# A change to a kernel

A Trainium2 kernel in Tile for eight cores. Each change is traced through the code before it is run; then its result is given, and at the end why.

## The reference

~~~python
import numpy as np
import jax
import jax.numpy as jnp
def _softmax(x, axis=-1):
    return jax.nn.softmax(x, axis=axis)
def _gelu(x):
    return jax.nn.gelu(x, approximate=True)
def _silu(x):
    return jax.nn.silu(x)
def _sigmoid(x):
    return jax.nn.sigmoid(x)
def _layernorm(x, axis=-1, eps=1e-05):
    m = jnp.mean(x, axis=axis, keepdims=True)
    v = jnp.var(x, axis=axis, keepdims=True)
    return (x - m) / jnp.sqrt(v + eps)
def _scatter_add(tgt, idx, src, axis=0):
    return tgt.at[idx].add(src)
def _segment_sum(src, seg, n):
    return jax.ops.segment_sum(src, seg, n)
kernel_name = 'mk_flamingo_gated_d1_seqx_r2_99710b'
def setup_float32(seed: int=0):
    np.random.seed(seed)
    _w = jnp.asarray
    def _rec_inputs():
        import jax
        import jax.numpy as jnp
        _rk = jax.random.key(0)
        x = -0.000125 + 0.9999 * jax.random.normal(jax.random.fold_in(_rk, 1), (4, 2048, 512), jnp.float32)
        _lenS = 2048 - jax.random.randint(jax.random.fold_in(_rk, 7), (4,), 0, max(1, 2048 // 4) + 1, jnp.int32)
        _lenS2 = 77 - jax.random.randint(jax.random.fold_in(_rk, 8), (4,), 0, max(1, 77 // 4) + 1, jnp.int32)
        _ctx_1024P = jax.random.normal(jax.random.fold_in(_rk, 11), (4, 16, 512), jnp.float32)
        _ctx_1024c = jax.random.dirichlet(jax.random.fold_in(_rk, 511), 0.3 * jnp.ones((16,), jnp.float32), (4, 77))
        _ctx_1024t = jnp.einsum('bsk,bkd->bsd', _ctx_1024c, _ctx_1024P)
        _ctx_1024t = _ctx_1024t * jax.lax.rsqrt(jnp.mean(jnp.square(_ctx_1024t)) + 1e-12) * 0.953939
        ctx_1024 = 4.13588e-05 + 0.999923 * (_ctx_1024t + 0.3 * jax.random.normal(jax.random.fold_in(_rk, 611), (4, 77, 512), jnp.float32))
        _g = jax.random.normal(jax.random.fold_in(_rk, 9001), (2, 1), jnp.float32)
        _g = jnp.sign(_g) * jnp.maximum(jnp.abs(_g), 1.0) + (_g == 0) * 1.0
        g_xattn = _g[0]
        g_ffn = _g[1]
        return (x, ctx_1024, g_xattn, g_ffn)
    x, ctx_1024, g_xattn, g_ffn = _rec_inputs()
    def _L0_xattn_setup():
        import jax, jax.numpy as jnp
        import numpy as np
        key = jax.random.key(0)
        k1, k2 = jax.random.split(key)
        hidden_states = jax.random.normal(k1, (8, 2048, 512), dtype=jnp.float32)
        visual_hidden_state = jax.random.normal(k2, (8, 512, 512), dtype=jnp.float32)
        return {'hidden_states': hidden_states, 'visual_hidden_state': visual_hidden_state}
    _L0_xattn_all = _L0_xattn_setup()
    _L0_xattn_in = {k: v for k, v in _L0_xattn_all.items() if k in ()}
    del _L0_xattn_all
    def _L0_ffn_setup():
        import jax, jax.numpy as jnp
        import numpy as np
        ALPHA = 1.0
        key = jax.random.key(0)
        ks = jax.random.split(key, 7)
        B, S, IN, OUT = (8, 4096, 512, 512)
        RANK, DDIM, UDIM = (4, 100, 50)
        return {'hidden_states': jax.random.normal(ks[0], (B, S, IN), dtype=jnp.float32), 'W': jax.random.normal(ks[1], (OUT, IN), dtype=jnp.float32) * 0.02, 'b': jax.random.normal(ks[2], (OUT,), dtype=jnp.float32) * 0.02, 'lora_down': jax.random.normal(ks[3], (RANK, DDIM), dtype=jnp.float32) * 0.1, 'lora_up': jax.random.normal(ks[4], (UDIM, RANK), dtype=jnp.float32) * 0.1, 'down_aux': jax.random.normal(ks[5], (DDIM, IN), dtype=jnp.float32) * 0.03, 'up_aux': jax.random.normal(ks[6], (OUT, UDIM), dtype=jnp.float32) * 0.03}
    _L0_ffn_all = _L0_ffn_setup()
    _L0_ffn_in = {k: v for k, v in _L0_ffn_all.items() if k in ('W', 'b', 'lora_down', 'lora_up', 'down_aux', 'up_aux')}
    del _L0_ffn_all
    return {'x': x, 'ctx_1024': ctx_1024, 'g_xattn': g_xattn, 'g_ffn': g_ffn, 'L0_ffn_W': _L0_ffn_in['W'], 'L0_ffn_b': _L0_ffn_in['b'], 'L0_ffn_lora_down': _L0_ffn_in['lora_down'], 'L0_ffn_lora_up': _L0_ffn_in['lora_up'], 'L0_ffn_down_aux': _L0_ffn_in['down_aux'], 'L0_ffn_up_aux': _L0_ffn_in['up_aux']}
def reference_float32(x, ctx_1024, g_xattn, g_ffn, L0_ffn_W, L0_ffn_b, L0_ffn_lora_down, L0_ffn_lora_up, L0_ffn_down_aux, L0_ffn_up_aux):
    import jax
    import jax.numpy as jnp
    def _L0_xattn_ref(hidden_states, visual_hidden_state):
        import jax, jax.numpy as jnp
        import numpy as np
        fusion_scores = jnp.einsum('bsd,bvd->bsv', hidden_states, visual_hidden_state)
        fusion_probs = jax.nn.softmax(fusion_scores, axis=-1)
        fusion_output = jnp.einsum('bsv,bvd->bsd', fusion_probs, visual_hidden_state)
        return fusion_output
    def _L0_ffn_ref(hidden_states, W, b, lora_down, lora_up, down_aux, up_aux):
        import jax, jax.numpy as jnp
        import numpy as np
        ALPHA = 1.0
        lilora_weight = up_aux @ (lora_up @ (lora_down @ down_aux))
        base = jnp.einsum('bsi,oi->bso', hidden_states, W) + b
        delta = jnp.einsum('bsi,oi->bso', hidden_states, lilora_weight)
        return base + ALPHA * delta
    x = x + jnp.tanh(g_xattn[0]) * _L0_xattn_ref(_layernorm(x, axis=-1), ctx_1024)
    x = x + jnp.tanh(g_ffn[0]) * _L0_ffn_ref(_layernorm(x, axis=-1), L0_ffn_W, L0_ffn_b, L0_ffn_lora_down, L0_ffn_lora_up, L0_ffn_down_aux, L0_ffn_up_aux)
    return x
_drawn_inputs = setup_float32
def setup_float32(seed=0):
    import zlib
    import numpy as np
    out = dict(_drawn_inputs(seed))
    spreads = {}
    factors = {'L0_ffn_b': 4.324,
     'L0_ffn_lora_down': 3.111,
     'L0_ffn_lora_up': 3.38,
     'L0_ffn_down_aux': 3.202,
     'L0_ffn_up_aux': 3.347}
    for name, (base, spread) in spreads.items():
        noise = np.random.default_rng([zlib.crc32(name.encode()), seed]).standard_normal(out[name].shape)
        drawn = base * np.exp(spread * noise) if base else spread * noise
        out[name] = jnp.asarray(drawn.astype(out[name].dtype))
    for name, factor in factors.items():
        out[name] = (out[name] * factor).astype(out[name].dtype)
    return out
def setup_inputs():
    return {k: jnp.asarray(v).astype(jnp.bfloat16) for k, v in setup_float32(0).items()}
def reference(**inputs):
    out = reference_float32(**{k: v.astype(jnp.float32) for k, v in inputs.items()})
    return jax.tree.map(lambda v: v.astype(jnp.bfloat16), out)
~~~

## The kernel

This version passes the check below.

~~~python
from concourse import bass, mybir
from concourse.libnrt import PhysicalAddress, get_dma_mask_from_physical, logical_to_physical_core_id
AF = mybir.ActivationFunctionType
ALU = mybir.AluOpType
BF = mybir.dt.bfloat16
F32 = mybir.dt.float32
ET = mybir.EngineType
R, T, P, D, V = 8, 8, 128, 512, 77
VE = V + 2
EPS = 1e-5
ARMS = 128
UP = 72
def input_shard_spec():
    return {
        "x": (("core_a", "core_b"), "hbm", None),
        "ctx_1024": (("core_a", "core_b"), None, None),
    }
def kernel(tc, ins, outs):
    nc = tc.nc
    with (
        tc.sbuf_pool(name="const", bufs=1) as cp,
        tc.sbuf_pool(name="work", bufs=3) as wp,
        tc.psum_pool(name="ps", bufs=1) as pp,
        tc.manual_schedule(engines={ET.PE, ET.DVE, ET.Activation, ET.SP, ET.Pool}),
        nc.allow_non_contiguous_dma(reason="50x4 factor read transposed"),
    ):
        body(nc, tc, cp, wp, pp, ins, outs)
class Planner:
    HOP = {ET.PE: 0.21, ET.Activation: 0.20, ET.DVE: 0.20, ET.Pool: 0.2}
    OWN = {ET.PE: 0.0, ET.Activation: 0.14, ET.DVE: 0.12, ET.Pool: 0.1}
    def __init__(self):
        self.ops, self.writer, self.readers = [], {}, {}
    def load(self, buf, at):
        self.ops.append(dict(eng=None, dur=0.0, fn=None, deps=set(), at=at, due=None))
        self.writer[buf] = len(self.ops) - 1
        self.readers[buf] = []
    def either(self, ac, dv, fn, r=(), w=()):
        i = len(self.ops)
        on_dve = i in ON_DVE
        self.add(ET.DVE if on_dve else ET.Activation, dv if on_dve else ac, lambda: fn(on_dve), r=r, w=w)
        self.ops[i]["alt"] = {ET.Activation: ac, ET.DVE: dv}
    def add(self, eng, dur, fn, r=(), w=(), due=None, at=0.0):
        i, deps = len(self.ops), set()
        for b in r:
            if b in self.writer:
                deps.add(self.writer[b])
        for b in w:
            if b in self.writer:
                deps.add(self.writer[b])
            deps.update(self.readers.get(b, ()))
        deps.discard(i)
        self.ops.append(dict(eng=eng, dur=dur, fn=fn, deps=deps, at=at, due=due))
        for b in r:
            self.readers.setdefault(b, []).append(i)
        for b in w:
            self.writer[b], self.readers[b] = i, []
    def hop(self, a, b):
        if a["eng"] is None:
            return 0.0
        return self.OWN[b["eng"]] if a["eng"] == b["eng"] else self.HOP[b["eng"]]
    def emit(self, order, filler):
        if not order:
            order = [i for i, o in enumerate(self.ops) if o["eng"] is not None]
        for i in order:
            filler() if i < 0 else self.ops[i]["fn"]()
ON_DVE = {37, 50, 69, 70, 88, 114, 127, 166, 267}
ORDER = [
    20, -1, -1, -1, -1, -1, -1, -1, -1, -1, -1, -1, -1, -1, -1, -1, -1, -1, -1, -1, -1, 36, 21, 22, 30, 37, 31,
    -1, -1, 23, 38, 34, 25, 24, 26, 51, 39, 27, 35, 40, 28, 32, 29, 41, 43, 42, 57, 33, 44, 63, 54, 45, 64, 87,
    89, 46, 52, 58, 88, 55, 53, 60, 47, 90, 61, 48, 56, 113, 141, 75, 49, 62, 71, 91, 50, 72, 115, 65, 59, 76, 94,
    80, 77, 92, 116, 66, 95, 81, 93, 142, 102, 117, 118, 143, 96, 82, 69, 144, 97, 167, 83, 73, 84, 98, 74, 168,
    99, 78, 119, 114, 170, 67, 145, 100, 85, 171, 68, 101, 120, 169, 139, 70, 104, 129, 121, 107, 140, 79, 122,
    103, 108, 86, 105, 123, 146, 109, 219, 106, 111, 128, 124, 147, 110, 125, 148, 112, 149, 126, 165, 127, 155,
    150, 166, 130, 131, 133, 132, 151, 137, 191, 134, 220, 152, 221, 172, 135, 193, 153, 181, 136, 192, 157, 138,
    156, 222, 154, 163, 173, 194, 159, 223, 195, 196, 174, 160, 198, 245, 175, 158, 180, 197, 199, 161, 246, 176,
    200, 247, 162, 177, 248, 201, 164, 178, 217, 249, 179, 207, 202, 218, 203, 182, 183, 185, 184, 186, 204, 189,
    243, 224, 187, 205, 233, 225, 188, 244, 208, 226, 209, 190, 227, 206, 211, 215, 228, 212, 229, 213, 250, 230,
    214, 210, 251, 231, 259, 252, 235, 216, 253, 234, 232, 241, 237, 254, 238, 255, 239, 236, 240, 256, 258, 257,
    242, 260, 261, 263, 262, 264, 267, 265, 266, 268,
]
def body(nc, tc, sp, wp, pp, ins, outs):
    x = ins["x"].rearrange("b s d -> (b s) d").rearrange("(p t) d -> p t d", p=P)
    ctx = ins["ctx_1024"].rearrange("b s d -> (b s) d")
    out = outs[0].rearrange("b s d -> (b s) d").rearrange("(r p t) d -> p r t d", r=R, p=P)
    W = ins["L0_ffn_W"].rearrange("(c p) i -> p c i", p=P)
    upa = ins["L0_ffn_up_aux"].rearrange("(c p) u -> p c u", p=P)
    def sb(shape, dt, name):
        return sp.tile(shape, dt, name=name)
    every = sb([P, T, R, D], BF, "every")
    x_sb = [sb([P, n, D], BF, f"x_sb{i}") for i, n in enumerate((1, 1, 2, 4))]
    y_sb = [sb([P, D], BF, f"y{t}") for t in range(T)]
    W_sb = [sb([P, D], BF, f"w{c}") for c in range(4)]
    C = sb([VE, D], BF, "C")
    Cc = sb([V, D], BF, "Cc")
    ident = sb([P, P], BF, "ident")
    gx = sb([P, 2], BF, "gx")
    ld = sb([4, 100], BF, "ld")
    luT = sb([4, UP], BF, "luT")
    da = sb([100, D], BF, "da")
    ua = sb([P, 4, UP], BF, "ua")
    warm = sb([P, 256], BF, "warm")
    def xt(t):
        k, o = ((0, 0), (1, 0), (2, 0), (2, 1), (3, 0), (3, 1), (3, 2), (3, 3))[t]
        return x_sb[k][:, o]
    nc.scalar.preload_act_table_set("natural_log_exp_and_others")
    nc.vector.memset(luT[:, 50:UP], 0.0)
    nc.vector.memset(ua[:, :, 50:UP], 0.0)
    nc.vector.memset(ident[:], 1.0)
    nc.vector.memset(warm[:], 0.0)
    nc.vector.memset(C[64:VE, :], 0.0)
    nc.sync.dma_start(out=Cc[:], in_=ctx)
    nc.sync.dma_start(out=x_sb[0][:], in_=x[:, 0:1])
    nc.sync.dma_start(out=ld[:], in_=ins["L0_ffn_lora_down"][:, :])
    nc.sync.dma_start(out=da[:], in_=ins["L0_ffn_down_aux"][:, :])
    nc.sync.dma_start(out=ua[:, :, 0:50], in_=upa)
    for c in range(4):
        nc.sync.dma_start(out=W_sb[c][:], in_=W[:, c])
    nc.sync.dma_start(out=x_sb[1][:], in_=x[:, 1:2])
    nc.sync.dma_start(out=C[0:V, :], in_=ctx)
    nc.sync.dma_start(out=C[V + 1 : V + 2, :], in_=ins["L0_ffn_b"][:].unsqueeze(0))
    nc.sync.dma_start(out=x_sb[2][:], in_=x[:, 2:4])
    nc.sync.dma_start(out=x_sb[3][:], in_=x[:, 4:8])
    nc.gpsimd.dma_start(out=luT[:, 0:50], in_=ins["L0_ffn_lora_up"][:, :].rearrange("u r -> r u"))
    nc.gpsimd.dma_start(out=gx[:, 0:1], in_=ins["g_xattn"][:].unsqueeze(0).to_broadcast([P, 1]))
    nc.gpsimd.dma_start(out=gx[:, 1:2], in_=ins["g_ffn"][:].unsqueeze(0).to_broadcast([P, 1]))
    nc.gpsimd.affine_select(out=ident[:], in_=ident[:], pattern=[[-1, P]], compare_op=ALU.is_equal,
                            fill=0.0, base=0, channel_multiplier=1)
    eps = sb([P, 1], F32, "eps")
    nc.vector.memset(eps[:], EPS)
    cT = sb([P, 4, VE], BF, "cT")
    nc.vector.memset(cT[:, :, V : V + 1], 1.0)
    nc.vector.memset(cT[:, :, V + 1 : VE], 0.0)
    pl = Planner()
    for buf, at in (("Cc", 2.25), ("x0", 2.8), ("ld", 2.85), ("da", 3.5), ("ua", 3.85), ("w0", 4.35), ("w1", 4.75),
                    ("w2", 5.15), ("w3", 5.55), ("x1", 5.95), ("C", 6.25), ("x2", 7.2), ("x3", 7.2), ("x4", 8.8),
                    ("x5", 8.8), ("x6", 8.8), ("x7", 8.8), ("luT", 2.95), ("gx", 4.0), ("ident", 2.6)):
        pl.load(buf, at)
    bank = [pp.tile([P, D], F32, name=f"bank{k}") for k in range(8)]
    tp = bank[6][:].bitcast(BF).rearrange("p (k c q) -> p k c q", k=2, c=4)
    mp = bank[7][:].bitcast(BF)
    warm_ps = bank[0][:, 0:P]
    def filler():
        nc.tensor.matmul(warm_ps, lhsT=warm[:, 0:P], rhs=warm[:, 0:P], start=True, stop=True)
    NB = 4
    def rot(shape, dt, name, n=NB):
        return [sb(shape, dt, f"{name}_{k}") for k in range(n)]
    xT, E, pT, u = rot([P, 4, P], BF, "xT"), rot([P, V], BF, "E"), rot([VE, P], BF, "pT"), rot([P, D], F32, "u")
    PXa = sb([P, NB, VE], BF, "PX")
    PX = [PXa[:, k] for k in range(NB)]
    mv, b6 = rot([P, 2], F32, "mv"), rot([P, 6], F32, "b6")
    ln0, rs, nb, sm, v1, ln1, r2 = (rot([P, 1], F32, n) for n in ("ln0", "rs", "nb", "sm", "v1", "ln1", "r2"))
    pj = rot([P, V], F32, "pj")
    tg = sb([P, 2], F32, "tg")
    t1, t2 = tg[:, 0:1], tg[:, 1:2]
    WT = sb([P, 4, D], BF, "WT")
    WTc = WT[:].rearrange("p i (c q) -> p i c q", c=4)
    CW = sb([VE, D], BF, "CW")
    G = sb([V, V], BF, "G")
    A = sb([100, UP], BF, "A")
    M = sb([UP, D], BF, "M")
    uT = sb([UP, 4, P], BF, "uT")
    cb6, cmv, cc = sb([V, 6], F32, "cb6"), sb([V, 2], F32, "cmv"), sb([V, D], BF, "cc")
    ge = sb([P, 2], F32, "ge")
    def cp(dve, out, in_, scale=None):
        if dve:
            nc.vector.tensor_scalar_mul(out, in_, scale) if scale is not None else nc.vector.tensor_copy(out, in_)
        else:
            nc.scalar.mul(out, in_, scale) if scale is not None else nc.scalar.copy(out, in_)
    DV, AC, PEN = ET.DVE, ET.Activation, ET.PE
    DUE0, STEP = 9.0, 2.6
    def tile_front(t):
        k, q, Sb = t % NB, t % 2, 4 + t % 2
        kk = lambda n: f"{n}{k}"
        S = bank[Sb][:, 0:V]
        def f():
            for ic in range(4):
                nc.tensor.transpose(tp[:, q, ic, :], xt(t)[:, ic * P : (ic + 1) * P], ident[:])
        pl.add(PEN, 0.22, f, r=[f"x{t}", "ident"], w=["b6"])
        pl.either(0.48, 0.335, lambda v: cp(v, xT[k][:], tp[:, q]), r=["b6"], w=[kk("xT")])
        pl.add(DV, 0.60, lambda: nc.vector.bn_stats(b6[k][:], xt(t)), r=[f"x{t}"], w=[kk("b6")])
        pl.add(DV, 0.075, lambda: nc.vector.bn_aggr(mv[k][:], b6[k][:]), r=[kk("b6")], w=[kk("mv")])
        pl.add(DV, 0.07, lambda: nc.vector.tensor_scalar_mul(PX[k][:, V : V + 1], mv[k][:, 0:1], -1.0),
               r=[kk("mv")], w=[kk("pxm")])
        pl.add(AC, 0.19, lambda: nc.scalar.activation(out=ln0[k][:], in_=mv[k][:, 1:2], func=AF.Ln, bias=eps[:]),
               r=[kk("mv")], w=[kk("ln0")])
        pl.add(AC, 0.10, lambda: nc.scalar.activation(out=rs[k][:], in_=ln0[k][:], func=AF.Exp, scale=-0.5),
               r=[kk("ln0")], w=[kk("rs")])
        def f():
            for ic in range(4):
                nc.tensor.matmul(S, lhsT=xT[k][:, ic, :], rhs=cT[:, ic, 0:V], start=ic == 0, stop=ic == 3)
        pl.add(PEN, 0.14, f, r=[kk("xT"), "cT"], w=[f"b{Sb}"])
        pl.add(DV, 0.145, lambda: nc.vector.reduce_max(out=nb[k][:], in_=S, axis=mybir.AxisListType.X, negate=True),
               r=[f"b{Sb}"], w=[kk("nb")])
        pl.add(DV, 0.07, lambda: nc.vector.tensor_mul(nb[k][:], nb[k][:], rs[k][:]),
               r=[kk("nb"), kk("rs")], w=[kk("nb")])
        pl.add(AC, 0.40, lambda: nc.scalar.activation(out=E[k][:], in_=S, func=AF.Exp, scale=rs[k][:], bias=nb[k][:],
                                                      accum_out=sm[k][:]),
               r=[f"b{Sb}", kk("nb"), kk("rs")], w=[kk("E"), kk("sm")])
        pl.add(DV, 0.075, lambda: nc.vector.reciprocal(sm[k][:], sm[k][:]), r=[kk("sm")], w=[kk("sm")])
        pl.add(DV, 0.23, lambda: nc.vector.tensor_scalar(out=PX[k][:, 0:V], in0=E[k][:], scalar1=sm[k][:],
                                                         scalar2=t1, op0=ALU.mult, op1=ALU.mult),
               r=[kk("E"), kk("sm"), "tg"], w=[kk("px")])
        pts = mp[0:VE, q * P : (q + 1) * P]
        pl.add(PEN, 0.06, lambda: nc.tensor.transpose(pts, PX[k], ident[:]),
               r=[kk("px"), kk("pxm"), "pxt", "ident"], w=["b7"])
        pl.either(0.16, 0.14, lambda v: cp(v, pT[k][:], pts), r=["b7"], w=[kk("pT")])
    def tile_back(t):
        k, q, Sb, Zb, Ub = t % NB, t % 2, 4 + t % 2, t % 2, 2 + t % 2
        kk = lambda n: f"{n}{k}"
        S, Z, U = bank[Sb][:, 0:V], bank[Zb][:], bank[Ub][:]
        H = [slice(0, 256), slice(256, 512)] if t == 0 else [slice(0, 512)]
        zb = [f"b{Zb}", f"b{Zb}h"] if t == 0 else [f"b{Zb}"]
        if t == 0:
            z_open = []
            for c in range(4):
                def f(c=c):
                    for ic in range(4):
                        nc.tensor.matmul(Z.rearrange("p (c q) -> p c q", c=4)[:, c], lhsT=xT[k][:, ic, :],
                                         rhs=WTc[:, ic, c], start=not z_open, stop=False,
                                         skip_group_check=True)
                        z_open.append(c)
                pl.add(PEN, 0.22, f, r=[kk("xT"), f"WT{c}"], w=zb)
        else:
            def f():
                for ic in range(4):
                    nc.tensor.matmul(Z, lhsT=xT[k][:, ic, :], rhs=WT[:, ic, :], start=ic == 0, stop=False)
            pl.add(PEN, 0.86, f, r=[kk("xT"), "WT0", "WT1", "WT2", "WT3"], w=[f"b{Zb}", f"b{Zb}h"])
        pl.add(PEN, 0.22, lambda: nc.tensor.matmul(U, lhsT=ident[:], rhs=xt(t), start=True, stop=False),
               r=[f"x{t}", "ident"], w=[f"b{Ub}", f"b{Ub}h"])
        pl.add(PEN, 0.04, lambda: nc.tensor.matmul(S, lhsT=pT[k][0:V, :], rhs=G[:], start=False, stop=True,
                                                   skip_group_check=True),
               r=[kk("pT"), "G"], w=[f"b{Sb}"])
        pl.add(PEN, 0.22, lambda: nc.tensor.matmul(U, lhsT=pT[k][:], rhs=C[:], start=False, stop=True),
               r=[kk("pT"), "C"], w=[f"b{Ub}"])
        for h, sl in enumerate(H):
            pl.add(PEN, 0.22 / len(H), lambda sl=sl: nc.tensor.matmul(
                Z[:, sl], lhsT=pT[k][:], rhs=CW[:, sl], start=False, stop=True, skip_group_check=t == 0),
                r=[kk("pT"), f"CW{h}"] if t == 0 else [kk("pT"), "CW0", "CW1"], w=[zb[h]])
        pl.add(DV, 0.21, lambda: nc.vector.tensor_tensor_reduce(
            out=pj[k][:], in0=PX[k][:, 0:V], in1=S, scale=2.0 / D, scalar=mv[k][:, 1:2], op0=ALU.mult, op1=ALU.add,
            accum_out=v1[k][:]), r=[kk("px"), f"b{Sb}", kk("mv")], w=[kk("v1"), kk("pj")])
        pl.add(DV, 0.07, lambda: nc.vector.tensor_scalar_max(v1[k][:], v1[k][:], 0.0), r=[kk("v1")], w=[kk("v1")])
        pl.add(AC, 0.19, lambda: nc.scalar.activation(out=ln1[k][:], in_=v1[k][:], func=AF.Ln, bias=eps[:]),
               r=[kk("v1")], w=[kk("ln1")])
        pl.add(AC, 0.10, lambda: nc.scalar.activation(out=r2[k][:], in_=ln1[k][:], func=AF.Exp, scale=-0.5),
               r=[kk("ln1")], w=[kk("r2")])
        pl.either(0.48, 0.66, lambda v: cp(v, u[k][:], U), r=[f"b{Ub}"], w=[kk("u")])
        for h, sl in enumerate(H):
            pl.add(DV, 0.12 + 0.54 / len(H), lambda sl=sl: nc.vector.scalar_tensor_tensor(
                out=y_sb[t][:, sl], in0=Z[:, sl], scalar=r2[k][:], in1=u[k][:, sl], op0=ALU.mult, op1=ALU.add),
                r=[zb[h], kk("r2"), kk("u")], w=[f"y{t}{h}"], due=DUE0 + STEP * t - (0.5 if t == 0 and h == 0 else 0))
    pl.add(DV, 0.60, lambda: nc.vector.bn_stats(cb6[:], Cc[:]), r=["Cc"], w=["cb6"])
    pl.add(DV, 0.075, lambda: nc.vector.bn_aggr(cmv[:], cb6[:]), r=["cb6"], w=["cmv"])
    pl.add(DV, 0.26, lambda: nc.vector.tensor_scalar(out=cc[:], in0=Cc[:], scalar1=cmv[:, 0:1], scalar2=None,
                                                     op0=ALU.subtract), r=["Cc", "cmv"], w=["cc"])
    cTp = mp[:, 0 : 4 * (V + 1)].rearrange("p (c v) -> p c v", c=4)
    def f():
        for ic in range(4):
            nc.tensor.transpose(cTp[:, ic, 0:V], cc[:, ic * P : (ic + 1) * P], ident[0:V, 0:V])
    pl.add(PEN, 0.13, f, r=["cc", "ident"], w=["b7"])
    pl.either(0.31, 0.225, lambda v: cp(v, cT[:, :, 0:V], cTp[:, :, 0:V]), r=["b7"],
           w=["cT"])
    pl.add(AC, 0.1, lambda: nc.scalar.activation(out=ge[:], in_=gx[:], func=AF.Exp, scale=-2.0), r=["gx"], w=["ge"])
    pl.add(DV, 0.07, lambda: nc.vector.tensor_scalar(out=ge[:], in0=ge[:], scalar1=1e30, scalar2=1.0, op0=ALU.min,
                                                     op1=ALU.add), r=["ge"], w=["ge"])
    pl.add(DV, 0.08, lambda: nc.vector.reciprocal(ge[:], ge[:]), r=["ge"], w=["ge"])
    pl.add(DV, 0.07, lambda: nc.vector.tensor_scalar(out=tg[:], in0=ge[:], scalar1=2.0, scalar2=-1.0, op0=ALU.mult,
                                                     op1=ALU.add), r=["ge"], w=["tg"])
    pl.add(DV, 0.07, lambda: nc.vector.tensor_copy(PXa[:, :, V + 1 : VE],
                                                   t2.unsqueeze(1).to_broadcast([P, NB, 1])), r=["tg"], w=["pxt"])
    A_ps = bank[5][0:100, 0:UP]
    pl.add(PEN, 0.08, lambda: nc.tensor.matmul(A_ps, lhsT=ld[:], rhs=luT[:], start=True, stop=True),
           r=["ld", "luT"], w=["b5"])
    pl.either(0.1, 0.12, lambda v: cp(v, A[:], A_ps), r=["b5"], w=["A"])
    M_ps = bank[7][0:UP, :]
    pl.add(PEN, 0.22, lambda: nc.tensor.matmul(M_ps, lhsT=A[:], rhs=da[:], start=True, stop=True),
           r=["A", "da"], w=["b7"])
    pl.either(0.48, 0.66, lambda v: cp(v, M[:], M_ps), r=["b7"], w=["M"])
    uT_ps = bank[5][0:UP, 0:256].bitcast(BF).rearrange("p (c q) -> p c q", c=4)
    def f():
        for c in range(4):
            nc.tensor.transpose(uT_ps[:, c, :], ua[:, c, :], ident[:])
    pl.add(PEN, 0.22, f, r=["ua", "ident"], w=["b5"])
    pl.either(0.48, 0.335, lambda v: cp(v, uT[:], uT_ps), r=["b5"], w=["uT"])
    tile_front(0)
    for c, b in enumerate((2, 3, 1, 5)):
        wps = bank[b][:].rearrange("p (i q) -> p i q", i=4)
        def f(c=c, wps=wps):
            for ic in range(4):
                nc.tensor.matmul(wps[:, ic, :], lhsT=W_sb[c][:, ic * P : (ic + 1) * P], rhs=ident[:],
                                 start=ic == 0, stop=False, skip_group_check=True)
        pl.add(PEN, 0.22, f, r=[f"w{c}", "ident"], w=[f"b{b}", f"b{b}h"])
        def f(c=c, wps=wps):
            for ic in range(4):
                nc.tensor.matmul(wps[:, ic, :], lhsT=M[:, ic * P : (ic + 1) * P], rhs=uT[:, c, :],
                                 start=False, stop=True, skip_group_check=True)
        pl.add(PEN, 0.22, f, r=["M", "uT"], w=[f"b{b}", f"b{b}h"])
        pl.either(0.57, 0.66, lambda v, c=c, wps=wps: cp(v, WTc[:, :, c], wps, t2),
                  r=[f"b{b}", f"b{b}h", "tg"], w=[f"WT{c}"])
    G_ps = bank[0][0:V, 0:V]
    def f():
        for ic in range(4):
            nc.tensor.matmul(G_ps, lhsT=cT[:, ic, 0:V], rhs=cT[:, ic, 0:V], start=ic == 0, stop=ic == 3)
    pl.add(PEN, 0.14, f, r=["cT"], w=["b0"])
    pl.either(0.12, 0.14, lambda v: cp(v, G[:], G_ps, 0.5), r=["b0"], w=["G"])
    CW_ps = bank[3][0:VE, :]
    CW_v = CW_ps.rearrange("p (c q) -> p c q", c=4)
    cw_open = []
    for c in range(4):
        def f(c=c):
            for ic in range(4):
                nc.tensor.matmul(CW_v[:, c], lhsT=cT[:, ic, :], rhs=WTc[:, ic, c], start=not cw_open,
                                 stop=ic == 3, skip_group_check=True)
                cw_open.append(c)
        pl.add(PEN, 0.22, f, r=["cT", f"WT{c}"], w=["b3" if c < 2 else "b3h"])
    for h in range(2):
        sl = slice(256 * h, 256 * h + 256)
        pl.either(0.27, 0.335, lambda v, sl=sl: cp(v, CW[:, sl], CW_ps[:, sl]), r=[("b3", "b3h")[h]], w=[f"CW{h}"])
    for t in range(T):
        if t:
            tile_front(t)
        tile_back(t)
    pl.emit(ORDER, filler)
    gather(nc, tc, every, y_sb, out)
def pieces():
    near, far = (1, 4), (4, 8)
    todo = [(0, slice(0, 256), [near, far]), (0, slice(256, 512), [near, far]), (1, slice(0, D), [near, far])]
    todo += [(t, slice(0, D), [(1, 8)]) for t in range(2, T)]
    k, res = 0, []
    for t, cols, groups in todo:
        res.append((t, cols, [(a, b, k + i) for i, (a, b) in enumerate(groups)]))
        k += len(groups)
    return k, res
def gather(nc, tc, every, y_sb, out):
    n_sems, todo = pieces()
    with tc.collective(replica_groups=[list(range(R))], shared_outs=[every[:]], sems=n_sems) as cc_:
        for arm in tc.SwitchCoreId([ET.Pool, ET.SP], n=ARMS):
            rank = arm.logical % R
            def phys(r):
                return logical_to_physical_core_id(arm.logical - rank + r, arm.node_id_4, trn_type="TRN2")
            root = phys(0)
            if rank == 0:
                cc_.wait_entry_barrier(synchronizes=[every[:]])
                for t, cols, groups in todo:
                    nc.sync.dma_start(out=out[:, 0, t, cols], in_=y_sb[t][:, cols])
                    for a, b, k in groups:
                        n = sum(bin(get_dma_mask_from_physical(phys(r), root)).count("1") for r in range(a, b))
                        cc_.wait_inc(cc_.sems[k], n, acquire=[every[:, t, a:b, cols]])
                        nc.sync.dma_start(out=out[:, a:b, t, cols], in_=every[:, t, a:b, cols])
            else:
                pa = PhysicalAddress.from_phys(root, node_id=arm.node_id_4)
                mask = get_dma_mask_from_physical(phys(rank), root)
                for t, cols, groups in todo:
                    k = next(k for a, b, k in groups if a <= rank < b)
                    cc_.remote_dma(
                        every[:, t, rank, cols], y_sb[t][:, cols], remote_sem=cc_.sems[k],
                        pid=pa.pnc, routing_id=pa.rid, dma_engine_mask=mask,
                    )
~~~

## The check

Each version is built for the chip and then run in the instruction-level simulator with its race detector on. The run must end, and the outputs must be finite and agree with the reference within bounds. A version can fail by a data race, a semaphore race, a deadlock, NaN or inf, wrong values, a read of memory that it has not written, or a refusal by the build. The simulator fills memory that was never written with NaN and refuses most reads of bytes that still belong to an earlier tile. Tile gives a tile its slot at its first write; tiles of one tag take their slots in the order in which the code first writes them, while other ready work may be reordered; a deadlock over slots is found when the kernel is built.

## Change 1, to the kernel above

~~~diff
--- before.py
+++ after.py
@@ -10,6 +10,9 @@
 EPS = 1e-5
 ARMS = 128
 UP = 72
+SPLIT = 5
+Z0 = (0, 0)
+CWB = (3, 1)
 def input_shard_spec():
     return {
         "x": (("core_a", "core_b"), "hbm", None),
@@ -63,19 +66,19 @@
             order = [i for i, o in enumerate(self.ops) if o["eng"] is not None]
         for i in order:
             filler() if i < 0 else self.ops[i]["fn"]()
-ON_DVE = {37, 50, 69, 70, 88, 114, 127, 166, 267}
+ON_DVE = {37, 62, 114, 179, 192, 267}
 ORDER = [
-    20, -1, -1, -1, -1, -1, -1, -1, -1, -1, -1, -1, -1, -1, -1, -1, -1, -1, -1, -1, -1, 36, 21, 22, 30, 37, 31,
-    -1, -1, 23, 38, 34, 25, 24, 26, 51, 39, 27, 35, 40, 28, 32, 29, 41, 43, 42, 57, 33, 44, 63, 54, 45, 64, 87,
-    89, 46, 52, 58, 88, 55, 53, 60, 47, 90, 61, 48, 56, 113, 141, 75, 49, 62, 71, 91, 50, 72, 115, 65, 59, 76, 94,
-    80, 77, 92, 116, 66, 95, 81, 93, 142, 102, 117, 118, 143, 96, 82, 69, 144, 97, 167, 83, 73, 84, 98, 74, 168,
-    99, 78, 119, 114, 170, 67, 145, 100, 85, 171, 68, 101, 120, 169, 139, 70, 104, 129, 121, 107, 140, 79, 122,
-    103, 108, 86, 105, 123, 146, 109, 219, 106, 111, 128, 124, 147, 110, 125, 148, 112, 149, 126, 165, 127, 155,
-    150, 166, 130, 131, 133, 132, 151, 137, 191, 134, 220, 152, 221, 172, 135, 193, 153, 181, 136, 192, 157, 138,
-    156, 222, 154, 163, 173, 194, 159, 223, 195, 196, 174, 160, 198, 245, 175, 158, 180, 197, 199, 161, 246, 176,
-    200, 247, 162, 177, 248, 201, 164, 178, 217, 249, 179, 207, 202, 218, 203, 182, 183, 185, 184, 186, 204, 189,
-    243, 224, 187, 205, 233, 225, 188, 244, 208, 226, 209, 190, 227, 206, 211, 215, 228, 212, 229, 213, 250, 230,
-    214, 210, 251, 231, 259, 252, 235, 216, 253, 234, 232, 241, 237, 254, 238, 255, 239, 236, 240, 256, 258, 257,
+    20, -1, -1, -1, -1, -1, -1, -1, -1, -1, -1, -1, -1, -1, -1, -1, -1, -1, -1, -1, -1, 36, 21, 22, 30, 38, 31,
+    -1, -1, 23, 34, 25, 37, 24, 26, 51, 39, 27, 40, 35, 28, 43, 29, 41, 32, 44, 57, 42, 54, 33, 45, 60, 87, 46,
+    89, 52, 58, 88, 47, 61, 90, 48, 55, 53, 91, 63, 62, 49, 113, 64, 56, 75, 115, 71, 94, 92, 50, 65, 114, 93, 66,
+    59, 95, 193, 76, 72, 69, 77, 96, 67, 116, 80, 97, 68, 219, 103, 118, 120, 70, 98, 81, 73, 117, 84, 99, 74,
+    121, 78, 82, 141, 100, 79, 119, 129, 83, 101, 122, 139, 85, 104, 123, 105, 86, 140, 102, 107, 124, 142, 111,
+    108, 125, 245, 109, 106, 144, 165, 110, 143, 145, 194, 126, 146, 112, 166, 128, 196, 147, 127, 195, 148, 197,
+    167, 130, 149, 131, 191, 133, 168, 137, 132, 150, 134, 169, 151, 172, 135, 155, 192, 170, 152, 136, 181, 173,
+    171, 220, 153, 217, 138, 222, 156, 157, 218, 174, 221, 159, 154, 175, 160, 246, 223, 247, 161, 176, 248, 198,
+    177, 163, 158, 199, 178, 243, 162, 200, 249, 179, 207, 201, 164, 183, 182, 244, 202, 180, 185, 203, 189, 186,
+    187, 224, 204, 188, 184, 225, 205, 233, 226, 209, 190, 227, 208, 206, 215, 211, 228, 212, 229, 213, 250, 214,
+    230, 210, 251, 231, 259, 252, 235, 216, 253, 234, 232, 241, 237, 254, 238, 255, 239, 236, 240, 256, 258, 257,
     242, 260, 261, 263, 262, 264, 267, 265, 266, 268,
 ]
 def body(nc, tc, sp, wp, pp, ins, outs):
@@ -209,33 +212,33 @@
         kk = lambda n: f"{n}{k}"
         S, Z, U = bank[Sb][:, 0:V], bank[Zb][:], bank[Ub][:]
         H = [slice(0, 256), slice(256, 512)] if t == 0 else [slice(0, 512)]
-        zb = [f"b{Zb}", f"b{Zb}h"] if t == 0 else [f"b{Zb}"]
+        zk = Z0 if t == 0 else (Zb,)
         if t == 0:
-            z_open = []
+            z_open = set()
             for c in range(4):
                 def f(c=c):
                     for ic in range(4):
-                        nc.tensor.matmul(Z.rearrange("p (c q) -> p c q", c=4)[:, c], lhsT=xT[k][:, ic, :],
-                                         rhs=WTc[:, ic, c], start=not z_open, stop=False,
+                        nc.tensor.matmul(bank[Z0[c // 2]][:, c * P : (c + 1) * P], lhsT=xT[k][:, ic, :],
+                                         rhs=WTc[:, ic, c], start=Z0[c // 2] not in z_open, stop=False,
                                          skip_group_check=True)
-                        z_open.append(c)
-                pl.add(PEN, 0.22, f, r=[kk("xT"), f"WT{c}"], w=zb)
+                        z_open.add(Z0[c // 2])
+                pl.add(PEN, 0.22, f, r=[kk("xT"), f"WT{c}"], w=[f"b{Z0[c // 2]}"])
         else:
             def f():
                 for ic in range(4):
                     nc.tensor.matmul(Z, lhsT=xT[k][:, ic, :], rhs=WT[:, ic, :], start=ic == 0, stop=False)
-            pl.add(PEN, 0.86, f, r=[kk("xT"), "WT0", "WT1", "WT2", "WT3"], w=[f"b{Zb}", f"b{Zb}h"])
+            pl.add(PEN, 0.86, f, r=[kk("xT"), "WT0", "WT1", "WT2", "WT3"], w=[f"b{Zb}"])
         pl.add(PEN, 0.22, lambda: nc.tensor.matmul(U, lhsT=ident[:], rhs=xt(t), start=True, stop=False),
-               r=[f"x{t}", "ident"], w=[f"b{Ub}", f"b{Ub}h"])
+               r=[f"x{t}", "ident"], w=[f"b{Ub}"])
         pl.add(PEN, 0.04, lambda: nc.tensor.matmul(S, lhsT=pT[k][0:V, :], rhs=G[:], start=False, stop=True,
                                                    skip_group_check=True),
                r=[kk("pT"), "G"], w=[f"b{Sb}"])
         pl.add(PEN, 0.22, lambda: nc.tensor.matmul(U, lhsT=pT[k][:], rhs=C[:], start=False, stop=True),
                r=[kk("pT"), "C"], w=[f"b{Ub}"])
         for h, sl in enumerate(H):
-            pl.add(PEN, 0.22 / len(H), lambda sl=sl: nc.tensor.matmul(
-                Z[:, sl], lhsT=pT[k][:], rhs=CW[:, sl], start=False, stop=True, skip_group_check=t == 0),
-                r=[kk("pT"), f"CW{h}"] if t == 0 else [kk("pT"), "CW0", "CW1"], w=[zb[h]])
+            pl.add(PEN, 0.22 / len(H), lambda h=h, sl=sl: nc.tensor.matmul(
+                bank[zk[h]][:, sl], lhsT=pT[k][:], rhs=CW[:, sl], start=False, stop=True, skip_group_check=t == 0),
+                r=[kk("pT"), f"CW{h}"] if t == 0 else [kk("pT"), "CW0", "CW1"], w=[f"b{zk[h]}"])
         pl.add(DV, 0.21, lambda: nc.vector.tensor_tensor_reduce(
             out=pj[k][:], in0=PX[k][:, 0:V], in1=S, scale=2.0 / D, scalar=mv[k][:, 1:2], op0=ALU.mult, op1=ALU.add,
             accum_out=v1[k][:]), r=[kk("px"), f"b{Sb}", kk("mv")], w=[kk("v1"), kk("pj")])
@@ -246,9 +249,9 @@
                r=[kk("ln1")], w=[kk("r2")])
         pl.either(0.48, 0.66, lambda v: cp(v, u[k][:], U), r=[f"b{Ub}"], w=[kk("u")])
         for h, sl in enumerate(H):
-            pl.add(DV, 0.12 + 0.54 / len(H), lambda sl=sl: nc.vector.scalar_tensor_tensor(
-                out=y_sb[t][:, sl], in0=Z[:, sl], scalar=r2[k][:], in1=u[k][:, sl], op0=ALU.mult, op1=ALU.add),
-                r=[zb[h], kk("r2"), kk("u")], w=[f"y{t}{h}"], due=DUE0 + STEP * t - (0.5 if t == 0 and h == 0 else 0))
+            pl.add(DV, 0.12 + 0.54 / len(H), lambda h=h, sl=sl: nc.vector.scalar_tensor_tensor(
+                out=y_sb[t][:, sl], in0=bank[zk[h]][:, sl], scalar=r2[k][:], in1=u[k][:, sl], op0=ALU.mult, op1=ALU.add),
+                r=[f"b{zk[h]}", kk("r2"), kk("u")], w=[f"y{t}{h}"], due=DUE0 + STEP * t - (0.5 if t == 0 and h == 0 else 0))
     pl.add(DV, 0.60, lambda: nc.vector.bn_stats(cb6[:], Cc[:]), r=["Cc"], w=["cb6"])
     pl.add(DV, 0.075, lambda: nc.vector.bn_aggr(cmv[:], cb6[:]), r=["cb6"], w=["cmv"])
     pl.add(DV, 0.26, lambda: nc.vector.tensor_scalar(out=cc[:], in0=Cc[:], scalar1=cmv[:, 0:1], scalar2=None,
@@ -289,33 +292,32 @@
             for ic in range(4):
                 nc.tensor.matmul(wps[:, ic, :], lhsT=W_sb[c][:, ic * P : (ic + 1) * P], rhs=ident[:],
                                  start=ic == 0, stop=False, skip_group_check=True)
-        pl.add(PEN, 0.22, f, r=[f"w{c}", "ident"], w=[f"b{b}", f"b{b}h"])
+        pl.add(PEN, 0.22, f, r=[f"w{c}", "ident"], w=[f"b{b}"])
         def f(c=c, wps=wps):
             for ic in range(4):
                 nc.tensor.matmul(wps[:, ic, :], lhsT=M[:, ic * P : (ic + 1) * P], rhs=uT[:, c, :],
                                  start=False, stop=True, skip_group_check=True)
-        pl.add(PEN, 0.22, f, r=["M", "uT"], w=[f"b{b}", f"b{b}h"])
+        pl.add(PEN, 0.22, f, r=["M", "uT"], w=[f"b{b}"])
         pl.either(0.57, 0.66, lambda v, c=c, wps=wps: cp(v, WTc[:, :, c], wps, t2),
-                  r=[f"b{b}", f"b{b}h", "tg"], w=[f"WT{c}"])
+                  r=[f"b{b}", "tg"], w=[f"WT{c}"])
     G_ps = bank[0][0:V, 0:V]
     def f():
         for ic in range(4):
             nc.tensor.matmul(G_ps, lhsT=cT[:, ic, 0:V], rhs=cT[:, ic, 0:V], start=ic == 0, stop=ic == 3)
     pl.add(PEN, 0.14, f, r=["cT"], w=["b0"])
     pl.either(0.12, 0.14, lambda v: cp(v, G[:], G_ps, 0.5), r=["b0"], w=["G"])
-    CW_ps = bank[3][0:VE, :]
-    CW_v = CW_ps.rearrange("p (c q) -> p c q", c=4)
-    cw_open = []
+    cw_open = set()
     for c in range(4):
         def f(c=c):
             for ic in range(4):
-                nc.tensor.matmul(CW_v[:, c], lhsT=cT[:, ic, :], rhs=WTc[:, ic, c], start=not cw_open,
-                                 stop=ic == 3, skip_group_check=True)
-                cw_open.append(c)
-        pl.add(PEN, 0.22, f, r=["cT", f"WT{c}"], w=["b3" if c < 2 else "b3h"])
+                nc.tensor.matmul(bank[CWB[c // 2]][0:VE, c * P : (c + 1) * P], lhsT=cT[:, ic, :],
+                                 rhs=WTc[:, ic, c], start=CWB[c // 2] not in cw_open, stop=ic == 3,
+                                 skip_group_check=True)
+                cw_open.add(CWB[c // 2])
+        pl.add(PEN, 0.22, f, r=["cT", f"WT{c}"], w=[f"b{CWB[c // 2]}"])
     for h in range(2):
         sl = slice(256 * h, 256 * h + 256)
-        pl.either(0.27, 0.335, lambda v, sl=sl: cp(v, CW[:, sl], CW_ps[:, sl]), r=[("b3", "b3h")[h]], w=[f"CW{h}"])
+        pl.either(0.27, 0.335, lambda v, h=h, sl=sl: cp(v, CW[:, sl], bank[CWB[h]][0:VE, sl]), r=[f"b{CWB[h]}"], w=[f"CW{h}"])
     for t in range(T):
         if t:
             tile_front(t)
@@ -323,9 +325,9 @@
     pl.emit(ORDER, filler)
     gather(nc, tc, every, y_sb, out)
 def pieces():
-    near, far = (1, 4), (4, 8)
-    todo = [(0, slice(0, 256), [near, far]), (0, slice(256, 512), [near, far]), (1, slice(0, D), [near, far])]
-    todo += [(t, slice(0, D), [(1, 8)]) for t in range(2, T)]
+    near, far, half = (1, 4), (4, 8), (slice(0, 256), slice(256, 512))
+    todo = [(0, h, [near, far]) for h in half] + [(t, h, [(1, 8)]) for t in range(1, SPLIT) for h in half]
+    todo += [(t, slice(0, D), [(1, 8)]) for t in range(SPLIT, T)]
     k, res = 0, []
     for t, cols, groups in todo:
         res.append((t, cols, [(a, b, k + i) for i, (a, b) in enumerate(groups)]))
~~~

### Trace

1. Hunks in order.
 - Constants: `SPLIT = 5`, `Z0 = (0, 0)`, `CWB = (3, 1)`.
 - `ON_DVE` and `ORDER`: new engine picks, new emission order.
 - `tile_back`: tile 0's Z goes to `bank[Z0[c // 2]]`; `z_open` becomes a set; the "h" names are dropped.
 - W loop: "h" names dropped on banks 2, 3, 1, 5.
 - CW: columns 0:256 in bank 3, 256:512 in bank 1; `cw_open` becomes a set.
 - `pieces()`: tiles 1 to 4 also go in halves, with new semaphore counts.

2. Numbering first, since `emit` follows `ORDER` without checking `deps`. There are 20 loads (0 to 19). Then come 20-22 the context statistics and cc, 23/24 cT, 25-29 gates, 30/31 A, 32/33 M and 34/35 uT. Front 0 is 36-50, W is 51-62 (three per c), G is 63/64, CW is 65-68 with copies 69/70, and back 0 is 71-86. Front t is 15 ops and back t is 11: 87-101, 102-112, 113-127, 128-138, and so on to 258-268. The last index in `ORDER` is 268, so the total agrees; no op was added or removed.

3. `ON_DVE` must name `either` ops: 37 (xT0), 62 (W, c=3), 114 (xT2), 179 (pT of tile 4), 192 (xT5), 267 (u of tile 7). All six are. Op 62 is a new pairing: `nc.vector.tensor_scalar_mul(out, in_, scale)` with `t2`, a [128,1] F32 pointer scalar. Its only tensor input is in PSUM and its output is bf16 in SBUF. The Trainium skill's VectorE page allows a [P,1] scalar operand. Legal.

4. Setup chain in the new order: 30, 38, 31, 23, 34, 25, 37, 24, 26, 51, 39, 27, 40, 35, 28, 43, 29, 41, 32, 44, 57, 42, 54, 33, 45, 60. Bank 5: A (30) is read by 31 before uT (34); 35 reads uT before 60 writes W there. Bank 7: 24 reads cTp before 32 writes M; 33 reads M before 49. `rs` (42) precedes 45, and `tg` (28) precedes 48 and 53. No read precedes its writer here.

5. Bank 1 now carries W c=2 (57, 58, read by 59), then CW half 1 (67, 68, read by 70), then Z of tile 1 (102). Can 67 overwrite W before 59 reads it? `ORDER` has 65, 114, 93, 66, 59, 95, 193, 76, 72, 69, 77, 96, 67, 116, 80, 97, 68, then 70, with 102 much later. 59 precedes 67, 70 follows 68, and 102 follows 70. Tile orders same-bank accesses by that emission order, which closes it.

6. Bank 3: W c=1 is read by 56 ("64, 56, 75"), then 65, 66, copy 69, then 103, U of tile 1. 103 comes after 69, while half 1 lives elsewhere. Its write to the whole of bank 3 would have destroyed half 1 in the old layout, but `bank[CWB[h]][0:VE, sl]` reads half 1 from bank 1. That question is settled.

7. Accumulate bits for CW. At 65, ic=0, bank 3 is not in `cw_open`, so start is True; the add sits in the ic loop, so ic=1..3 are False. 66 has no start, and its columns 128:256 were cleared by 65, so it overwrites and then accumulates. At 67, ic=0, bank 1 is not in the set, so start is True and stale W bits are cleared. The output has 79 partitions, so quadrants 0 to 2 are cleared, which covers every partition that 67 and 68 write. 68 (columns 384:512) overwrites clear bits. Correct sums.

8. Z of tile 0, bank 0: G 63 is read by 64 before 71. 71 starts; 72, 73, 74 find bank 0 in `z_open` and start False. No other start reaches bank 0 until 128, since all fillers precede 63. WT0..3 come from 53, 56, 59, 62, each before its reader 71..74. 78 follows 69 and 72; 79 follows 70 and 74. 85 and 86 read bank 0 afterwards, and 128 follows 86. `zk` has two entries for t=0 and one otherwise, so `zk[h]` is in range. The lambdas bind `h=h`.

9. Bank 2: 53 reads W before 75; 77 precedes 84; 129 follows 84. Bank 4: 43, then 46 reads, 76 adds, 80 reads, and 120 follows 80. Bank 5: 62 precedes 94; 97 precedes 104, then 107, and 146 follows 107.

10. Statistics hoisted far ahead reuse 4-deep buffers. Does 193 (stats of tile 5, `b6[1]`) beat 90, the aggregate of tile 1? 90 is earlier. 219 follows 116; 245 follows 142; 167 follows 39. The mv overwrites: 194 follows 107, the last reader of `mv[1]`; 168 follows 80; 220 follows 133; 246 follows 159. The mean column of PX: 195 follows 100, 169 follows 49, 221 follows 126, 247 follows 152. The rs overwrites: 197 follows 97, 223 follows 123, 249 follows 149. Each holds.

11. Middle and last tiles. xT reuse: 166 follows 74; 192 follows 102; 218 follows 128; 244 follows 154. Transposes in bank 6: 113 after 88, 139 after 114, 165 after 140, 191 after 166, 217 after 192, 243 after 218. pT reuse: 179 follows 79. Bank 4: 172 follows 133, and 224 follows 185. Bank 5: 198 follows 159, and 250 follows 211. U banks: 155 after 111, 181 after 137, 207 after 163, 233 after 189, 259 after 215. Z banks: 154 after 112, 180 after 138, 206 after 164, 232 after 190. The tail from 251 on is the old one.

12. `pieces()`: tile 0 has 2 halves of 2 groups, k = 0..3. Tiles 1..4 have 2 halves of one group, k = 4..11. Tiles 5..7 give k = 12..14. So `n_sems` is 15, formerly 12. Each sender finds exactly one group with `a <= rank < b`, since (1,4)+(4,8) and (1,8) both cover 1..7. The root's `n` sums the mask bits of ranks a..b-1, and each semaphore serves one piece, so no increment from another piece can meet a wait. Columns are 0:256 and 256:512 or the full 512: every byte of `every[:, t, 1:8]` is received once and stored once, and rank 0 stores its own `y_sb` slice. A half-row is 512 bytes. Fifteen is small beside 256 hardware semaphores; the builder's own cap is not printed.

13. Weighing: the riskiest new access is CW half 1 in bank 1, closed by 59 before 67, by start at 67, and by 70 before 102. Early statistics are closed by step 10. No fault was found; the version is expected to pass, with residual risk in a missed inversion of the long list.

Verdict before the run: it passes the check (chance of passing: 93 in 100).

### Result

The version passed the check.

## Why change 1 passed

A near version gave wrong values:

~~~text
AssertionError: relative error 1.688573e-01 > 2e-2
assert 0.1688572689074152 < 0.02
~~~

From that version to this one:

~~~diff
--- before.py
+++ after.py
@@ -220,7 +220,7 @@
                     for ic in range(4):
                         nc.tensor.matmul(bank[Z0[c // 2]][:, c * P : (c + 1) * P], lhsT=xT[k][:, ic, :],
-                                         rhs=WTc[:, ic, c], start=c // 2 not in z_open, stop=False,
+                                         rhs=WTc[:, ic, c], start=Z0[c // 2] not in z_open, stop=False,
                                          skip_group_check=True)
-                        z_open.add(c // 2)
+                        z_open.add(Z0[c // 2])
                 pl.add(PEN, 0.22, f, r=[kk("xT"), f"WT{c}"], w=[f"b{Z0[c // 2]}"])
         else:
~~~

The place most likely to break is tile 0's Z. `Z0 = (0, 0)` puts all four column blocks in bank 0, so only one matmul there may carry `start=True`. `start=Z0[c // 2] not in z_open` with `z_open.add(Z0[c // 2])` keys the set by bank. Op 71 starts at its first `ic`, and 72, 73 and 74 find 0 in the set. The older code had the same protection from `start=not z_open`.

The near version keyed the set by half, `c // 2`. At c=2 the key 1 is absent, so the first matmul of op 73 starts again. By the Trainium skill's PSUM page, such a matmul clears the written bits of the whole 2 KiB bank in the quadrants it writes, leaving the data. With 128 output partitions that is all four quadrants, columns 0:256 included.

`ORDER` has 73 before 78, and 78 adds the CW product with `start=False`. On cleared bits it overwrites, so the first half of tile 0 loses `xT` times `WT`. The values stay finite, which fits the error of 1.688573e-01. The message names no element, but the key of `z_open` is all that differs between the two versions, and that pins the place.

CW may start twice, because `CWB = (3, 1)` gives each half its own bank.

On a chip. No chip run of this version is shown, and a pass in the simulator leaves that open.

The trace in hindsight. Step 8 decided it: 71 starts, then 72, 73 and 74 "find bank 0 in `z_open` and start False". That is exactly the line the near version lacked. Step 13 named CW half 1 in bank 1 as the riskiest access instead; its closure in steps 5 to 7 stands, but the near run bears on Z. The recounts hold: 20 loads, last id 268, 15 semaphores against 12. The pass settles, for the simulator, step 13's doubt about a missed inversion in `ORDER` and step 12's unprinted cap on semaphores.

To carry over. When a PSUM accumulation is parametrised over banks, check that the start flag is keyed by the physical bank and not by the logical piece: two pieces mapped to one bank and the same quadrants may have only one start if the earlier piece is still to be accumulated onto, or that later accumulate overwrites the earlier piece.
